# Rebalancing of the hit masks between ScalarE and VectorE, and a new schedule for the label dot products and the true-logit row at the end of the tile loop

A Trainium2 kernel in raw Bass, reviewed for correctness before it was run.

## The reference

~~~python
import numpy as np
import jax
import jax.numpy as jnp
def _softmax(x, axis=-1):
    return jax.nn.softmax(x, axis=axis)
def _gelu(x):
    return jax.nn.gelu(x, approximate=True)
def _silu(x):
    return jax.nn.silu(x)
def _sigmoid(x):
    return jax.nn.sigmoid(x)
def _layernorm(x, axis=-1, eps=1e-05):
    m = jnp.mean(x, axis=axis, keepdims=True)
    v = jnp.var(x, axis=axis, keepdims=True)
    return (x - m) / jnp.sqrt(v + eps)
def _scatter_add(tgt, idx, src, axis=0):
    return tgt.at[idx].add(src)
def _segment_sum(src, seg, n):
    return jax.ops.segment_sum(src, seg, n)
kernel_name = 'mk_rec_standalone_d1_rec_r8_748985'
def setup_inputs(seed: int=0):
    np.random.seed(seed)
    _w = jnp.asarray
    def _rec_inputs():
        import jax
        import jax.numpy as jnp
        _rk = jax.random.key(seed)
        r_movie_id = jax.random.randint(jax.random.fold_in(_rk, 1), (2048, 1), 145, 999883, jnp.int32)
        r_target_movie_id = jax.random.randint(jax.random.fold_in(_rk, 2), (2048, 1), 238, 999973, jnp.int32)
        return (r_movie_id, r_target_movie_id)
    r_movie_id, r_target_movie_id = _rec_inputs()
    def _L0_rec_setup():
        import jax, jax.numpy as jnp
        import numpy as np
        VOCAB = 125000
        EMBED = 64
        BATCH = 1024
        NUM_SAMPLED = 1024
        NEG_INF = -1000000000.0
        def _log_uniform_expected_count(ids, num_sampled, range_max):
            idsf = ids.astype(jnp.float32)
            p = (jnp.log(idsf + 2.0) - jnp.log(idsf + 1.0)) / jnp.log(float(range_max) + 1.0)
            return -jnp.expm1(num_sampled * jnp.log1p(-p))
        key = jax.random.key(seed)
        k1, k2, k3, k4, k5, k6 = jax.random.split(key, 6)
        movie_id = jax.random.randint(k1, (BATCH, 1), 0, VOCAB, dtype=jnp.int32)
        target_movie_id = jax.random.randint(k2, (BATCH, 1), 0, VOCAB, dtype=jnp.int32)
        sampled_ids = jax.random.randint(k3, (NUM_SAMPLED,), 0, VOCAB, dtype=jnp.int32)
        front_emb = jax.random.normal(k4, (VOCAB, EMBED), dtype=jnp.float32) * 0.05
        after_emb = jax.random.normal(k5, (VOCAB, EMBED), dtype=jnp.float32) * 0.05
        after_bias = jax.random.normal(k6, (VOCAB,), dtype=jnp.float32) * 0.05
        return {'movie_id': movie_id, 'target_movie_id': target_movie_id, 'sampled_ids': sampled_ids, 'front_emb': front_emb, 'after_emb': after_emb, 'after_bias': after_bias}
    _L0_rec_all = _L0_rec_setup()
    _L0_rec_in = {k: v for k, v in _L0_rec_all.items() if k in ('sampled_ids', 'front_emb', 'after_emb', 'after_bias')}
    del _L0_rec_all
    return {'r_movie_id': r_movie_id, 'r_target_movie_id': r_target_movie_id, 'L0_rec_sampled_ids': _L0_rec_in['sampled_ids'], 'L0_rec_front_emb': _L0_rec_in['front_emb'], 'L0_rec_after_emb': _L0_rec_in['after_emb'], 'L0_rec_after_bias': _L0_rec_in['after_bias']}
def reference(r_movie_id, r_target_movie_id, L0_rec_sampled_ids, L0_rec_front_emb, L0_rec_after_emb, L0_rec_after_bias):
    import jax
    import jax.numpy as jnp
    def _L0_rec_ref(movie_id, target_movie_id, sampled_ids, front_emb, after_emb, after_bias):
        import jax, jax.numpy as jnp
        import numpy as np
        VOCAB = 125000
        EMBED = 64
        BATCH = 1024
        NUM_SAMPLED = 1024
        NEG_INF = -1000000000.0
        def _log_uniform_expected_count(ids, num_sampled, range_max):
            idsf = ids.astype(jnp.float32)
            p = (jnp.log(idsf + 2.0) - jnp.log(idsf + 1.0)) / jnp.log(float(range_max) + 1.0)
            return -jnp.expm1(num_sampled * jnp.log1p(-p))
        inputs = front_emb[movie_id[:, 0]]
        labels = target_movie_id[:, 0]
        true_w = after_emb[labels]
        true_b = after_bias[labels]
        samp_w = after_emb[sampled_ids]
        samp_b = after_bias[sampled_ids]
        true_logits = jnp.sum(inputs * true_w, axis=-1) + true_b
        sampled_logits = jnp.einsum('bd,sd->bs', inputs, samp_w) + samp_b
        true_logits = true_logits - jnp.log(_log_uniform_expected_count(labels, NUM_SAMPLED, VOCAB))
        sampled_logits = sampled_logits - jnp.log(_log_uniform_expected_count(sampled_ids, NUM_SAMPLED, VOCAB))[None, :]
        hits = sampled_ids[None, :] == labels[:, None]
        sampled_logits = jnp.where(hits, sampled_logits + NEG_INF, sampled_logits)
        logits = jnp.concatenate([true_logits[:, None], sampled_logits], axis=1)
        loss = jax.nn.logsumexp(logits, axis=1) - logits[:, 0]
        return loss
    y = _L0_rec_ref(r_movie_id, r_target_movie_id, L0_rec_sampled_ids, L0_rec_front_emb, L0_rec_after_emb, L0_rec_after_bias)
    return y
_drawn_inputs = setup_inputs
def setup_inputs(seed=0):
    import zlib
    import numpy as np
    out = dict(_drawn_inputs(seed))
    spreads = {}
    factors = {'L0_rec_front_emb': 8.0, 'L0_rec_after_emb': 8.0, 'L0_rec_after_bias': 7.005}
    for name, (base, spread) in spreads.items():
        noise = np.random.default_rng([zlib.crc32(name.encode()), seed]).standard_normal(out[name].shape)
        drawn = base * np.exp(spread * noise) if base else spread * noise
        out[name] = jnp.asarray(drawn.astype(out[name].dtype))
    for name, factor in factors.items():
        out[name] = (out[name] * factor).astype(out[name].dtype)
    return out
~~~

## The kernel before

This version passed the check below.

~~~python
import math
import numpy as np
import concourse.bass as bass
from concourse import mybir
from concourse.alu_op_type import AluOpType as ALU
from contextlib import ExitStack
P = 128
VOCAB = 125000
EMBED = 64
AUG = EMBED + 1
SAMPLES = 1024
BATCH = 2048
SAMPLE_TILES = SAMPLES // P
TILES = BATCH // P
NEG_INF = -1e9
SLOTS = 3
X_GROUPS = [(0, 1), (1, 2)] + [(t, t + 2) for t in range(2, TILES, 2)]
ACT_MASKS = (0, 2, 4, 6, 8, 10, 12, 14, 15)
QUARTERS = 4
GROUP = 4
BANK = 512
CORR = SAMPLE_TILES + TILES
SQRT_HALF = 0.70710677
LOG_P = (0.070376836, -0.1151461, 0.116769984)
LOG_Q = (-0.12420141, 0.14249323, -0.16668057)
LOG_R = (0.20000714, -0.24999994, 0.3333333)
LN2_LOW, LN2_HIGH = -0.00021219444, 0.6933594
def log_uniform_loss(nc, ids, sample_row, front, after, out):
    f32, i32 = mybir.dt.float32, mybir.dt.int32
    ACT = mybir.ActivationFunctionType
    AX = mybir.AxisListType
    ctx = ExitStack()
    with ctx:
        def sb(name, shape, dt=f32):
            return ctx.enter_context(nc.sbuf_tensor(name, shape, dt))
        def sem(name):
            return ctx.enter_context(nc.semaphore(name))
        LAB = SAMPLE_TILES
        MOV = SAMPLE_TILES + TILES
        COLS = MOV + TILES
        id_cols = sb("id_cols", [P, COLS], i32)
        wrap = sb("wrap", [P, COLS])
        wrapped = sb("wrapped", [P, COLS])
        rows = sb("rows", [P, COLS], i32)
        label = sb("label", [P, TILES])
        neg_label = sb("neg_label", [P, TILES])
        sample_ids = sb("sample_ids", [P, SAMPLES], i32)
        ident = sb("ident", [P, P])
        big = sb("big", [P, 1])
        ln_big = sb("ln_big", [P, 1])
        w_rows = sb("w_rows", [P, SAMPLE_TILES, AUG])
        x_rows = sb("x_rows", [P, TILES, AUG])
        t_rows = sb("t_rows", [P, TILES, AUG])
        f32r = mybir.dt.float32r
        wT_high = sb("wT_high", [P, SAMPLES], f32r)
        wT_low = sb("wT_low", [P, SAMPLES], f32r)
        xT = sb("xT", [P, BATCH // P * P], f32r)
        b_cols = sb("b_cols", [P, SAMPLE_TILES])
        b_split = sb("b_split", [P, SAMPLE_TILES, 2], f32r)
        b_parts = sb("b_parts", [P, SAMPLES], f32r)
        ones = sb("ones", [P, P], f32r)
        masks = sb("masks", [P, TILES, SAMPLES])
        prod = sb("prod", [P, TILES, AUG])
        x12 = sb("x12", [P, 2 * CORR])
        expo = sb("expo", [P, 2 * CORR], i32)
        mant_i = sb("mant_i", [P, 2 * CORR], i32)
        small = sb("small", [P, 2 * CORR])
        expf = sb("expf", [P, 2 * CORR])
        mk = sb("mk", [P, 2 * CORR])
        r = sb("r", [P, 2 * CORR])
        r2 = sb("r2", [P, 2 * CORR])
        r3 = sb("r3", [P, 2 * CORR])
        pa = sb("pa", [P, 2 * CORR])
        pq = sb("pq", [P, 2 * CORR])
        pr = sb("pr", [P, 2 * CORR])
        half = sb("half", [P, 2 * CORR])
        logs = sb("logs", [P, 2 * CORR])
        diff = sb("diff", [P, CORR])
        tt = sb("tt", [P, CORR])
        ser = sb("ser", [P, CORR])
        et = sb("et", [P, CORR])
        quot = sb("quot", [P, CORR])
        sel = sb("sel", [P, CORR], i32)
        neg_id = sb("neg_id", [P, CORR])
        log_count = sb("log_count", [P, CORR])
        row_max = sb("row_max", [P, 2, TILES])
        sums = sb("sums", [P, TILES])
        dots = sb("dots", [P, TILES])
        top = sb("top", [P, TILES])
        shifted = sb("shifted", [P, 2, TILES])
        weights = sb("weights", [P, 2, TILES])
        total = sb("total", [P, TILES])
        log_total = sb("log_total", [P, TILES])
        loss = sb("loss", [P, TILES])
        psum = ctx.enter_context(nc.psum_tensor("psum", [P, 8, BANK], f32))
        def logits(t):
            return psum[:, 2 * (t % SLOTS):2 * (t % SLOTS) + 2, :].rearrange("p a n -> p (a n)")
        def x_bank(g):
            return 2 * SLOTS + g % 2
        def x_arrived(g):
            return sum(16 * (b - a) for a, b in X_GROUPS[g % 2:g + 1:2])
        def x_cols(g):
            a, b = X_GROUPS[g]
            return slice(a * P, b * P)
        ids_in = sem("ids_in")
        row_in = sem("row_in")
        rows_ok = sem("rows_ok")
        consts_ok = sem("consts_ok")
        ident_step = sem("ident_step")
        ident_ok = sem("ident_ok")
        labels_ok = sem("labels_ok")
        w_in = [sem(f"w_in{q}") for q in range(QUARTERS)]
        x_in = [sem(f"x_in{k}") for k in range(2)]
        t_in = [sem(f"t_in{k}") for k in range(GROUP)]
        step = sem("step")
        t_ready = sem("t_ready")
        et_ok = sem("et_ok")
        quot_ok = sem("quot_ok")
        log_count_ok = sem("log_count_ok")
        w_turned = sem("w_turned")
        wT_high_ok = sem("wT_high_ok")
        wT_low_ok = sem("wT_low_ok")
        b_split_ok = sem("b_split_ok")
        b_turned = sem("b_turned")
        b_parts_ok = sem("b_parts_ok")
        x_high_ok = sem("x_high_ok")
        x_turned = sem("x_turned")
        xT_ok = sem("xT_ok")
        logits_ok = sem("logits_ok")
        act_mask = sem("act_mask")
        act_square = sem("act_square")
        dve_mask = sem("dve_mask")
        max_ok = sem("max_ok")
        exp_ok = sem("exp_ok")
        dot_ok = sem("dot_ok")
        shifted_ok = sem("shifted_ok")
        weights_ok = sem("weights_ok")
        total_ok = sem("total_ok")
        log_ok = sem("log_ok")
        loss_ok = sem("loss_ok")
        out_ok = sem("out_ok")
        on_act = lambda t: t in ACT_MASKS
        act_masks = [t for t in range(TILES) if on_act(t)]
        dve_masks = [t for t in range(TILES) if not on_act(t)]
        block = ctx.enter_context(nc.Block())
        @block.sync
        def _(sp):
            sp.dma_start(id_cols[:, :], ids).then_inc(ids_in, 16)
            sp.dma_start(sample_ids[:, :], sample_row.rearrange("(a n) -> a n", a=1).to_broadcast([P, SAMPLES])).then_inc(row_in, 16)
            sp.wait_ge(loss_ok, 1)
            sp.dma_start(out.rearrange("(p t) -> p t", t=TILES), loss[:, :]).then_inc(out_ok, 16)
            sp.wait_ge(out_ok, 16)
        @block.gpsimd
        def _(pool):
            pool.memset(ident[:, :], 0.0).then_inc(ident_step, 1)
            pool.memset(x_rows[:, :, EMBED], 1.0).then_inc(consts_ok, 1)
            pool.memset(ones[:, :].bitcast(f32), 1.0).then_inc(consts_ok, 1)
            pool.memset(b_parts[:, :].bitcast(f32), 0.0).then_inc(consts_ok, 1)
            pool.wait_ge(ident_step, 1)
            pool.affine_select(out=ident[:, :], in_=ident[:, :], compare_op=ALU.not_equal, fill=1.0,
                               base=0, pattern=[[-1, P]], channel_multiplier=1).then_inc(ident_ok, 1)
            def gather(dst, table, col):
                return pool.indirect_dma_start(dst, None, table,
                                               bass.IndirectOffsetOnAxis(ap=rows[:, col:col + 1], axis=0))
            def x_group(g):
                if g >= 2:
                    pool.wait_ge(x_in[g % 2], x_arrived(g - 2))
                for t in range(*X_GROUPS[g]):
                    gather(x_rows[:, t, 0:EMBED], front, MOV + t).then_inc(x_in[g % 2], 16)
            def true_row(t):
                g, k = divmod(t, GROUP)
                if g:
                    pool.wait_ge(t_in[k], 16 * g)
                gather(t_rows[:, t, :], after, LAB + t).then_inc(t_in[k], 16)
            pool.wait_ge(rows_ok, 1)
            for j in range(SAMPLE_TILES):
                gather(w_rows[:, j, :], after, j).then_inc(w_in[j // 2], 16)
            for g in range(len(X_GROUPS)):
                x_group(g)
            for t in range(TILES):
                true_row(t)
        @block.tensor
        def _(pe):
            pe.wait_ge(ident_ok, 1)
            pe.wait_ge(consts_ok, 3)
            def turn_x(g):
                pe.wait_ge(x_in[g % 2], x_arrived(g))
                if g >= 2:
                    pe.wait_ge(xT_ok, g - 1)
                for i, t in enumerate(range(*X_GROUPS[g])):
                    m = nc.tensor.transpose(psum[0:EMBED, x_bank(g), i * P:(i + 1) * P], x_rows[:, t, 0:EMBED],
                                            ident[:, :])
                m.then_inc(x_turned, 1)
            def turn_w(q):
                pe.wait_ge(w_in[q], 32)
                for i in range(2):
                    m = nc.tensor.transpose(psum[0:EMBED, q, i * P:(i + 1) * P], w_rows[:, 2 * q + i, 0:EMBED],
                                            ident[:, :])
                m.then_inc(w_turned, 1)
            def turn_b(h):
                for i in range(4):
                    m = nc.tensor.transpose(psum[0:2, 4 + h, i * P:(i + 1) * P],
                                            b_split[:, 4 * h + i, :].bitcast(f32), ident[:, :])
                m.then_inc(b_turned, 1)
            def warm(n):
                for _ in range(n):
                    nc.tensor.matmul(psum[:, 7, :], ones[:, :], ones[:, 0:1].to_broadcast([P, BANK]), start=True, stop=True)
            for q in range(QUARTERS):
                turn_w(q)
                warm((2, 4, 4, 0)[q])
            pe.wait_ge(b_split_ok, 1)
            turn_b(0)
            turn_b(1)
            warm(1)
            turn_x(0)
            turn_x(1)
            def score(t):
                if t >= SLOTS:
                    pe.wait_ge(exp_ok, t - SLOTS + 1)
                for h in range(2):
                    part = slice(h * BANK, (h + 1) * BANK)
                    o = psum[:, 2 * (t % SLOTS) + h, :]
                    x = xT[:, t * P:(t + 1) * P]
                    nc.tensor.matmul(o, x, wT_high[:, part], start=True, stop=False)
                    nc.tensor.matmul(o, x, wT_low[:, part], start=False, stop=False)
                    m = nc.tensor.matmul(o, ones[:, :], b_parts[:, part], start=False, stop=True)
                m.then_inc(logits_ok, 1)
            pe.wait_ge(wT_low_ok, QUARTERS)
            pe.wait_ge(b_parts_ok, 2)
            for t in range(TILES):
                if t % 2 == 0 and 2 <= t < TILES - 2:
                    turn_x(t // 2 + 2)
                for g, (a, b) in enumerate(X_GROUPS):
                    if a == t:
                        pe.wait_ge(xT_ok, g + 1)
                score(t)
                if t == 0:
                    turn_x(2)
        @block.scalar
        def _(act):
            nc.scalar.preload_act_table_set("natural_log_exp_and_others")
            made = [0]
            def square(t):
                nc.scalar.activation(masks[:, t, :], sample_ids[:, :], ACT.Square,
                                     bias=neg_label[:, t:t + 1], scale=1.0).then_inc(act_square, 1)
            def hit(t):
                made[0] += 1
                act.wait_ge(act_square, made[0])
                nc.scalar.activation(masks[:, t, :], masks[:, t, :], ACT.Exp, bias=ln_big[:, 0:1],
                                     scale=-256.0).then_inc(act_mask, 1)
            act.wait_ge(consts_ok, 3)
            act.wait_ge(row_in, 16)
            act.wait_ge(labels_ok, 1)
            def copy_w(q):
                act.wait_ge(w_turned, q + 1)
                c = slice(2 * q * P, (2 * q + 2) * P)
                nc.scalar.copy(wT_high[0:EMBED, c], psum[0:EMBED, q, 0:2 * P])
                nc.scalar.copy(wT_high[EMBED:, c], psum[0:EMBED, q, 0:2 * P]).then_inc(wT_high_ok, 1)
            def copy_b(h):
                act.wait_ge(b_turned, h + 1)
                nc.scalar.copy(b_parts[0:2, h * BANK:(h + 1) * BANK], psum[0:2, 4 + h, :]).then_inc(b_parts_ok, 1)
            def negate_x(g):
                act.wait_ge(x_turned, g + 1)
                n = x_cols(g).stop - x_cols(g).start
                nc.scalar.mul(xT[0:EMBED, x_cols(g)], psum[0:EMBED, x_bank(g), 0:n], -1.0).then_inc(x_high_ok, 1)
            square(0)
            hit(0)
            square(2)
            copy_w(0)
            hit(2)
            act.wait_ge(t_ready, 1)
            nc.scalar.activation(et[:, :], tt[:, :], ACT.Exp, scale=-1.0).then_inc(et_ok, 1)
            copy_w(1)
            square(4)
            copy_w(2)
            act.wait_ge(quot_ok, 1)
            nc.scalar.activation(log_count[:, :], quot[:, :], ACT.Ln).then_inc(log_count_ok, 1)
            hit(4)
            copy_w(3)
            copy_b(0)
            copy_b(1)
            negate_x(0)
            negate_x(1)
            square(6)
            hit(6)
            negate_x(2)
            square(8)
            between = {0: (hit, 8), 1: (square, 10), 2: (hit, 10), 3: (square, 12), 4: (hit, 12), 5: (hit, 14), 6: (hit, 15)}
            behind = {4: (square, 14), 5: (square, 15)}
            def exps(t):
                act.wait_ge(max_ok, t + 1)
                nc.scalar.activation(logits(t), logits(t), ACT.Exp, bias=row_max[:, 0, t:t + 1], scale=-1.0,
                                     accum_out=sums[:, t:t + 1]).then_inc(exp_ok, 1)
            for u in range(TILES // 2):
                exps(2 * u)
                if u + 2 < TILES // 2:
                    negate_x(u + 3)
                if u in between:
                    make, t = between[u]
                    make(t)
                exps(2 * u + 1)
                if u in behind:
                    make, t = behind[u]
                    make(t)
            act.wait_ge(shifted_ok, 1)
            nc.scalar.activation(weights[:, :, :], shifted[:, :, :], ACT.Exp).then_inc(weights_ok, 1)
            act.wait_ge(total_ok, 1)
            nc.scalar.activation(log_total[:, :], total[:, :], ACT.Ln).then_inc(log_ok, 1)
        @block.vector
        def _(dve):
            done = [0]
            V = nc.vector
            def make_mask(t):
                V.scalar_tensor_tensor(masks[:, t, :], sample_ids[:, :], label[:, t:t + 1],
                                       big[:, 0:1].to_broadcast([P, SAMPLES]), ALU.is_equal,
                                       ALU.mult).then_inc(dve_mask, 1)
            def link(ins):
                done[0] += 1
                ins.then_inc(step, 1)
                dve.wait_ge(step, done[0])
            def lower_w(q):
                dve.wait_ge(wT_high_ok, q + 1)
                c = slice(2 * q * P, (2 * q + 2) * P)
                for half in (slice(0, EMBED), slice(EMBED, P)):
                    m = V.tensor_tensor(wT_low[half, c], psum[0:EMBED, q, 0:2 * P], wT_high[0:EMBED, c].bitcast(f32),
                                        ALU.subtract)
                m.then_inc(wT_low_ok, 1)
            def lower_x(g):
                dve.wait_ge(x_high_ok, g + 1)
                n = x_cols(g).stop - x_cols(g).start
                V.scalar_tensor_tensor(xT[EMBED:, x_cols(g)], psum[0:EMBED, x_bank(g), 0:n], -1.0,
                                       xT[0:EMBED, x_cols(g)].bitcast(f32), ALU.mult, ALU.subtract).then_inc(xT_ok, 1)
            dve.wait_ge(ids_in, 16)
            link(V.tensor_scalar(wrap[:, :], id_cols[:, :], 0.0, float(VOCAB), ALU.is_lt, ALU.mult))
            link(V.scalar_tensor_tensor(wrapped[:, :], id_cols[:, :], float(VOCAB - 1), wrap[:, :], ALU.min, ALU.add))
            V.tensor_scalar(rows[:, :], wrapped[:, :], 0.0, None, ALU.max).then_inc(rows_ok, 1)
            V.memset(big[:, :], -NEG_INF)
            V.memset(ln_big[:, :], math.log(-NEG_INF))
            V.tensor_scalar(label[:, :], id_cols[:, LAB:MOV], 1.0, None, ALU.mult)
            link(V.tensor_scalar(neg_label[:, :], id_cols[:, LAB:MOV], -1.0, None, ALU.mult))
            V.tensor_scalar(neg_id[:, :], id_cols[:, 0:CORR], 0.0, 3e38, ALU.min, ALU.mult).then_inc(labels_ok, 1)
            V.tensor_scalar(x12[:, 0:CORR], id_cols[:, 0:CORR], 1.0, None, ALU.add)
            link(V.tensor_scalar(x12[:, CORR:], id_cols[:, 0:CORR], 2.0, None, ALU.add))
            bits = x12[:, :].bitcast(i32)
            V.tensor_scalar(expo[:, :], bits, 23, None, ALU.logical_shift_right)
            link(V.tensor_scalar(mant_i[:, :], bits, 0x7fffff, 0x3f000000, ALU.bitwise_and, ALU.bitwise_or))
            m = mant_i[:, :].bitcast(f32)
            V.tensor_scalar(small[:, :], m, SQRT_HALF, None, ALU.is_lt)
            link(V.scalar_tensor_tensor(mk[:, :], m, SQRT_HALF, m, ALU.is_lt, ALU.mult))
            V.scalar_tensor_tensor(expf[:, :], expo[:, :], 126.0, small[:, :], ALU.subtract, ALU.subtract)
            link(V.scalar_tensor_tensor(r[:, :], m, 1.0, mk[:, :], ALU.subtract, ALU.add))
            V.tensor_scalar(pa[:, :], r[:, :], LOG_P[0], LOG_P[1], ALU.mult, ALU.add)
            V.tensor_scalar(pq[:, :], r[:, :], LOG_Q[0], LOG_Q[1], ALU.mult, ALU.add)
            V.tensor_scalar(pr[:, :], r[:, :], LOG_R[0], LOG_R[1], ALU.mult, ALU.add)
            link(V.tensor_tensor(r2[:, :], r[:, :], r[:, :], ALU.mult))
            V.tensor_tensor(pa[:, :], pa[:, :], r[:, :], ALU.mult)
            V.tensor_tensor(pq[:, :], pq[:, :], r[:, :], ALU.mult)
            V.tensor_tensor(pr[:, :], pr[:, :], r[:, :], ALU.mult)
            V.scalar_tensor_tensor(half[:, :], r2[:, :], -0.5, r[:, :], ALU.mult, ALU.add)
            link(V.tensor_tensor(r3[:, :], r2[:, :], r[:, :], ALU.mult))
            link(V.scalar_tensor_tensor(pa[:, :], pa[:, :], LOG_P[2], r3[:, :], ALU.add, ALU.mult))
            link(V.scalar_tensor_tensor(pa[:, :], pq[:, :], LOG_Q[2], pa[:, :], ALU.add, ALU.add))
            link(V.tensor_tensor(pa[:, :], pa[:, :], r3[:, :], ALU.mult))
            link(V.scalar_tensor_tensor(pa[:, :], pr[:, :], LOG_R[2], pa[:, :], ALU.add, ALU.add))
            link(V.tensor_tensor(pa[:, :], pa[:, :], r3[:, :], ALU.mult))
            link(V.scalar_tensor_tensor(pa[:, :], expf[:, :], LN2_LOW, pa[:, :], ALU.mult, ALU.add))
            link(V.tensor_tensor(half[:, :], half[:, :], pa[:, :], ALU.add))
            link(V.scalar_tensor_tensor(logs[:, :], expf[:, :], LN2_HIGH, half[:, :], ALU.mult, ALU.add))
            link(V.tensor_tensor(diff[:, :], logs[:, CORR:], logs[:, 0:CORR], ALU.subtract))
            log_range = math.log(VOCAB + 1.0)
            c = [SAMPLES / (n * log_range ** n) for n in range(1, 6)]
            link(V.tensor_scalar(tt[:, :], diff[:, :], c[4], c[3], ALU.mult, ALU.add))
            link(V.tensor_tensor(tt[:, :], tt[:, :], diff[:, :], ALU.mult))
            for n in (2, 1, 0):
                link(V.scalar_tensor_tensor(tt[:, :], tt[:, :], c[n], diff[:, :], ALU.add, ALU.mult))
            e = [(-1.0) ** n / math.factorial(n + 1) for n in range(7)]
            V.tensor_scalar(sel[:, :], tt[:, :], 0.5, None, ALU.is_lt).then_inc(t_ready, 1)
            link(V.tensor_scalar(ser[:, :], tt[:, :], e[6], e[5], ALU.mult, ALU.add))
            link(V.tensor_tensor(ser[:, :], ser[:, :], tt[:, :], ALU.mult))
            for n in (4, 3, 2, 1, 0):
                link(V.scalar_tensor_tensor(ser[:, :], ser[:, :], e[n], tt[:, :], ALU.add, ALU.mult))
            dve.wait_ge(et_ok, 1)
            link(V.tensor_scalar(quot[:, :], et[:, :], -1.0, 1.0, ALU.mult, ALU.add))
            link(V.copy_predicated(quot[:, :], sel[:, :], ser[:, :]))
            V.tensor_tensor(quot[:, :], quot[:, :], neg_id[:, :], ALU.add).then_inc(quot_ok, 1)
            def split_b():
                for q in range(QUARTERS):
                    dve.wait_ge(w_in[q], 32)
                dve.wait_ge(log_count_ok, 1)
                link(V.tensor_tensor(b_cols[:, :], log_count[:, 0:SAMPLE_TILES], w_rows[:, :, EMBED], ALU.subtract))
                link(V.tensor_copy(b_split[:, :, 0], b_cols[:, :]))
                V.tensor_tensor(b_split[:, :, 1], b_cols[:, :], b_split[:, :, 0].bitcast(f32), ALU.subtract).then_inc(b_split_ok, 1)
            lower_w(0)
            lower_w(1)
            split_b()
            lower_w(2)
            lower_w(3)
            dve.wait_ge(row_in, 16)
            make_mask(dve_masks[0])
            lower_x(0)
            lower_x(1)
            make_mask(dve_masks[1])
            def top_logit(t):
                dve.wait_ge(logits_ok, t + 1)
                if on_act(t):
                    dve.wait_ge(act_mask, act_masks.index(t) + 1)
                else:
                    dve.wait_ge(dve_mask, dve_masks.index(t) + 1)
                V.tensor_tensor_reduce(out=logits(t), in0=logits(t), in1=masks[:, t, :],
                                       scale=1.0, scalar=3e38, op0=ALU.add, op1=ALU.min,
                                       accum_out=row_max[:, 0, t:t + 1]).then_inc(max_ok, 1)
            def dot(t):
                g, k = divmod(t, GROUP)
                dve.wait_ge(x_in[(t // 2 + 1) % 2], x_arrived(t // 2 + 1))
                dve.wait_ge(t_in[k], 16 * (g + 1))
                V.tensor_tensor_reduce(out=prod[:, t, :], in0=x_rows[:, t, :], in1=t_rows[:, t, :],
                                       scale=1.0, scalar=0.0, op0=ALU.mult, op1=ALU.add,
                                       accum_out=dots[:, t:t + 1]).then_inc(dot_ok, 1)
            dots_at = {8: 1, 9: 2, 10: 2, 11: 2, 12: 2, 13: 2, 14: 1}
            dots_done = 0
            dve.wait_ge(consts_ok, 3)
            for t in range(TILES):
                if t == TILES - 1:
                    while dots_done < TILES:
                        dot(dots_done)
                        dots_done += 1
                    dve.wait_ge(dot_ok, TILES)
                    link(V.tensor_tensor(row_max[:, 1, :], log_count[:, SAMPLE_TILES:], dots[:, :], ALU.subtract))
                top_logit(t)
                if t % 2 and t // 2 + 2 < TILES // 2:
                    lower_x(t // 2 + 3)
                if t == 0:
                    lower_x(2)
                if t % 2 == 0 and t // 2 + 2 < len(dve_masks):
                    make_mask(dve_masks[t // 2 + 2])
                for _ in range(dots_at.get(t, 0)):
                    dot(dots_done)
                    dots_done += 1
            dve.wait_ge(max_ok, TILES)
            link(V.tensor_tensor(top[:, :], row_max[:, 0, :], row_max[:, 1, :], ALU.min))
            V.tensor_tensor(shifted[:, 0, :], top[:, :], row_max[:, 0, :], ALU.subtract)
            V.tensor_tensor(shifted[:, 1, :], top[:, :], row_max[:, 1, :], ALU.subtract).then_inc(shifted_ok, 1)
            dve.wait_ge(weights_ok, 1)
            dve.wait_ge(exp_ok, TILES)
            link(V.tensor_tensor(total[:, :], sums[:, :], weights[:, 0, :], ALU.mult))
            V.tensor_tensor(total[:, :], total[:, :], weights[:, 1, :], ALU.add).then_inc(total_ok, 1)
            dve.wait_ge(log_ok, 1)
            V.tensor_tensor(loss[:, :], log_total[:, :], shifted[:, 1, :], ALU.subtract).then_inc(loss_ok, 1)
def kernel(**inputs):
    import concourse.bacc as bacc
    from concourse.bass_utils import run_bass_kernel_spmd as run
    nc = bacc.Bacc("TRN2", target_bir_lowering=False, num_devices=1)
    got = {k: np.asarray(v) for k, v in inputs.items()}
    sampled = got["L0_rec_sampled_ids"]
    arrays = {
        "ids": np.concatenate([sampled.reshape(SAMPLE_TILES, P).T, got["r_target_movie_id"].reshape(P, TILES),
                               got["r_movie_id"].reshape(P, TILES)], axis=1),
        "sample_row": sampled,
        "front": got["L0_rec_front_emb"],
        "after": np.concatenate([got["L0_rec_after_emb"], got["L0_rec_after_bias"].reshape(VOCAB, 1)], axis=1),
    }
    arrays = {k: np.ascontiguousarray(a) for k, a in arrays.items()}
    args = [nc.dram_tensor(k, a.shape, mybir.dt.from_np(a.dtype), kind="ExternalInput").ap()
            for k, a in arrays.items()]
    out = nc.dram_tensor("out", (BATCH,), mybir.dt.float32, kind="ExternalOutput").ap()
    log_uniform_loss(nc, *args, out)
    return run(nc, [arrays], core_ids=[0]).results[0]["out"]
~~~

## The change

The edit shortens the tail of the tile loop. Tile 13's hit mask moves to ScalarE and tile 14's to VectorE, and ScalarE's square and hit steps are spread afresh around the exponentials. The last label dot products run after `top_logit(14)` and `top_logit(15)`, so the last of them no longer holds back the last maximum. The true-logit subtraction moves behind the loop, where one wait on `dot_ok` is meant to cover both the dots and the row maxima.

~~~diff
--- before.py
+++ after.py
@@ -14,9 +14,9 @@
 TILES = BATCH // P
 NEG_INF = -1e9
 SLOTS = 3
 X_GROUPS = [(0, 1), (1, 2)] + [(t, t + 2) for t in range(2, TILES, 2)]
-ACT_MASKS = (0, 2, 4, 6, 8, 10, 12, 14, 15)
+ACT_MASKS = (0, 2, 4, 6, 8, 10, 12, 13, 15)
 QUARTERS = 4
 GROUP = 4
 BANK = 512
 CORR = SAMPLE_TILES + TILES
@@ -284,10 +284,10 @@
             square(6)
             hit(6)
             negate_x(2)
             square(8)
-            between = {0: (hit, 8), 1: (square, 10), 2: (hit, 10), 3: (square, 12), 4: (hit, 12), 5: (hit, 14), 6: (hit, 15)}
-            behind = {4: (square, 14), 5: (square, 15)}
+            between = {0: (hit, 8), 1: (hit, 10), 2: (square, 12), 3: (square, 13), 4: (hit, 13), 5: (square, 15), 6: (hit, 15)}
+            behind = {0: (square, 10), 2: (hit, 12)}
             def exps(t):
                 act.wait_ge(max_ok, t + 1)
                 nc.scalar.activation(logits(t), logits(t), ACT.Exp, bias=row_max[:, 0, t:t + 1], scale=-1.0,
                                      accum_out=sums[:, t:t + 1]).then_inc(exp_ok, 1)
@@ -415,18 +415,12 @@
                 dve.wait_ge(t_in[k], 16 * (g + 1))
                 V.tensor_tensor_reduce(out=prod[:, t, :], in0=x_rows[:, t, :], in1=t_rows[:, t, :],
                                        scale=1.0, scalar=0.0, op0=ALU.mult, op1=ALU.add,
                                        accum_out=dots[:, t:t + 1]).then_inc(dot_ok, 1)
-            dots_at = {8: 1, 9: 2, 10: 2, 11: 2, 12: 2, 13: 2, 14: 1}
+            dots_at = {8: 1, 9: 2, 10: 2, 11: 2, 12: 2, 13: 2, 14: 4, 15: 1}
             dots_done = 0
             dve.wait_ge(consts_ok, 3)
             for t in range(TILES):
-                if t == TILES - 1:
-                    while dots_done < TILES:
-                        dot(dots_done)
-                        dots_done += 1
-                    dve.wait_ge(dot_ok, TILES)
-                    link(V.tensor_tensor(row_max[:, 1, :], log_count[:, SAMPLE_TILES:], dots[:, :], ALU.subtract))
                 top_logit(t)
                 if t % 2 and t // 2 + 2 < TILES // 2:
                     lower_x(t // 2 + 3)
                 if t == 0:
@@ -435,9 +429,10 @@
                     make_mask(dve_masks[t // 2 + 2])
                 for _ in range(dots_at.get(t, 0)):
                     dot(dots_done)
                     dots_done += 1
-            dve.wait_ge(max_ok, TILES)
+            dve.wait_ge(dot_ok, TILES)
+            link(V.tensor_tensor(row_max[:, 1, :], log_count[:, SAMPLE_TILES:], dots[:, :], ALU.subtract))
             link(V.tensor_tensor(top[:, :], row_max[:, 0, :], row_max[:, 1, :], ALU.min))
             V.tensor_tensor(shifted[:, 0, :], top[:, :], row_max[:, 0, :], ALU.subtract)
             V.tensor_tensor(shifted[:, 1, :], top[:, :], row_max[:, 1, :], ALU.subtract).then_inc(shifted_ok, 1)
             dve.wait_ge(weights_ok, 1)
~~~

## The check

The check is the build for the chip, then a run in the instruction-level simulator with its race detector on. The run must end, and the outputs must be finite and agree with the reference within bounds. The ways it can end:

A. it passes
B. a data race: two accesses to the same memory (SBUF, PSUM or DRAM) that nothing orders, a PSUM bank conflict among them
C. a semaphore race: a wait that different increments can meet, or an increment or clear that is not ordered with a wait and can change what the wait sees
D. deadlock or hang: instructions wait on each other for ever, whether the build finds the cycle, the simulator stops, or the run times out
E. NaN or inf turns up in an output or on the way
F. wrong values: finite, but they differ from the reference by more than the check allows
G. a read of memory that was never written or still holds another tile's data, or an access out of bounds
H. the build refuses the kernel: no space, an operand or instruction that the hardware rules do not allow, or a check of the builder such as low-precision accumulation
I. the chip stops the program with an error

## The review, before the run

The riskiest place is the removed `dve.wait_ge(max_ok, TILES)`. The `top` instruction reads all of `row_max[:, 0, :]`, which `top_logit` writes through `accum_out`. A same-engine read after write on VectorE needs a semaphore, as the Trainium skill's VectorE page says of the DRAIN.

The wait left in its place is `dve.wait_ge(dot_ok, TILES)`, and for that wait to cover the row maxima a dot must come after `top_logit(15)`. The counts in `dots_at` are 1+2+2+2+2+2+4 = 15 through t = 14, plus 1 at t = 15, which makes 16. `dot(15)` is therefore issued after `top_logit(15)`. Value 16 arrives only when `dot(15)` completes, and the in-order queue has finished `top_logit(15)` by then.

The earlier passing version already relies on such cover. `neg_id` increments `labels_ok`, which VectorE never waits on, and `sel` increments `t_ready`. Both are read later behind `link` waits of later instructions. The `link` around the subtraction adds another completed instruction before `top`.

**row_max row 1.** It is written after the loop and read by `top` behind `link`. ScalarE's `exps` reads only `row_max[:, 0, t:t + 1]`, so the bytes are disjoint. `log_count` was waited for in `split_b`.

**act_square counts.** Squares run in the order 0, 2, 4, 6, 8, 10, 12, 13, 15, and each precedes its hit.
- u=0: `hit(8)` waits 5, then `square(10)` behind.
- u=1: `hit(10)` waits 6.
- u=2: `square(12)`, then `hit(12)` behind, waits 7.
- u=3: `square(13)`; u=4: `hit(13)` waits 8.
- u=5: `square(15)`; u=6: `hit(15)` waits 9.

At every hit, exactly that many squares have been issued, so no wait can be met by a wrong increment.

**act_mask counts.** The hits follow the sorted order of `act_masks`, so `act_masks.index(t) + 1` gives 7, 8 and 9 for tiles 12, 13 and 15. This is right.

**dve_mask counts.** `dve_masks` is [1, 3, 5, 7, 9, 11, 14]. Two masks are made before the loop, and t = 0, 2, 4, 6, 8 make indices 2 to 6. Tile 14's mask is made at t = 8 and waited for as value 7. Each tile has its own `masks` slice, written by one engine, so nothing is reused.

**Deadlock.** `hit(12)` sits behind `exps(5)`, `hit(13)` behind `exps(8)` and `hit(15)` behind `exps(12)`. Each needs only earlier maxima.
- `negate_x(7)`, ahead of `hit(13)`, needs `turn_x(7)`. That follows `score(9)`, which needs `exp_ok` 7, and it needs `xT_ok` 6, which comes from `lower_x(5)` at t = 5.
- `negate_x(8)`, after `exps(10)`, needs `turn_x(8)`. That follows `score(11)`, which needs `exp_ok` 9, and it needs `xT_ok` 7, which comes from t = 7.
- `score(15)` needs `exp_ok` 13, which comes before `hit(15)` in ScalarE's order.
- The dots wait only on gathers, and Pool gates those on its own DMA semaphores. There is no cycle.

**PSUM.** The slot waits in `score` and the bank waits in `turn_x` are unchanged. The moved masks and the dots touch SBUF only. Banks 6 and 7 still pass from `turn_x` to `negate_x` to `lower_x`.

**Dot inputs.** `dot(15)` waits for group 8 on `x_in[0]` and for `t_in[3]` at 64. `prod` and `dots` have one slice per tile, and all 16 are written before the subtraction.

**Numerics.** Tile 13 now uses exp(ln 1e9 − 256·d²), which is about 1e9 on a hit and underflows to 0 otherwise. Nine other masks already ran this way. Tile 14 uses the exact comparison. The final formula is the same.

**Tail.** `shifted_ok`, `weights_ok`, `exp_ok` at 16, `total_ok` and `log_ok` are unchanged. The build sees no new instruction form.

The place that deserves the least trust is the `dot_ok` wait standing in for `max_ok`. It holds only because `dot(15)` comes after `top_logit(15)`, and it does.

Chances: A 94%, B 3%, C 0.5%, D 1%, E 0.3%, F 0.7%, G 0.2%, H 0.2%, I 0.1%.

Forecast: A.

## The result

The version passed the check.

## An earlier try

An earlier version of this change deadlocked:

~~~text
DeadlockException: Deadlock detected!
simulate(): machine quiescent with 11 timeline(s) still parked — deadlock:
  core 0 I-499: parked on SemWait { wait: SyncWait { sync_type: semaphore, id: 138, ant_name: Some("shifted_ok"), wait_mode: sem_ge_imm, wait_value: Some(1), wait_reg: None }, receive_overhead_ns: 8 }
  core 0 I-501: parked on DeviceAcquire { device: Engine { engine: Activation, component: WAIT_STAGE }, role: OTHER, parts: DeviceParts { mask: 65535, mode: 0 } }
  core 0 I-55: parked on SemWait { wait: SyncWait { sync_type: semaphore, id: 142, ant_name: Some("loss_ok"), wait_mode: sem_ge_imm, wait_value: Some(1), wait_reg: None }, receive_overhead_ns: 0 }
  core 0 I-731: parked on SemWait { wait: SyncWait { sync_type: semaphore, id: 137, ant_name: Some("dot_ok"), wait_mode: sem_ge_imm, wait_value: Some(16), wait_reg: None }, receive_overhead_ns: 7 }
  core 0 I-733: parked on DeviceAcquire { device: Engine { engine: DVE, component: WAIT_STAGE }, role: OTHER, parts: DeviceParts { mask: 65535, mode: 0 } }
  core 0 I-735: parked on DeviceAcquire { device: Engine { engine: DVE, component: WAIT_STAGE }, role: OTHER, parts: DeviceParts { mask: 65535, mode: 0 } }
[cut]
~~~

From that version to this one:

~~~diff
--- before.py
+++ after.py
@@ -285,8 +285,8 @@
             hit(6)
             negate_x(2)
             square(8)
-            between = {0: (hit, 8), 1: (hit, 10), 2: (square, 12), 3: (hit, 12), 4: (square, 13), 5: (hit, 13), 6: (hit, 15)}
-            behind = {0: (square, 10), 5: (square, 15)}
+            between = {0: (hit, 8), 1: (hit, 10), 2: (square, 12), 3: (square, 13), 4: (hit, 13), 5: (square, 15), 6: (hit, 15)}
+            behind = {0: (square, 10), 2: (hit, 12)}
             def exps(t):
                 act.wait_ge(max_ok, t + 1)
                 nc.scalar.activation(logits(t), logits(t), ACT.Exp, bias=row_max[:, 0, t:t + 1], scale=-1.0,
@@ -416,7 +416,7 @@
                 V.tensor_tensor_reduce(out=prod[:, t, :], in0=x_rows[:, t, :], in1=t_rows[:, t, :],
                                        scale=1.0, scalar=0.0, op0=ALU.mult, op1=ALU.add,
                                        accum_out=dots[:, t:t + 1]).then_inc(dot_ok, 1)
-            dots_at = {8: 1, 9: 2, 10: 2, 11: 2, 12: 2, 13: 2, 14: 2, 15: 2}
+            dots_at = {8: 1, 9: 2, 10: 2, 11: 2, 12: 2, 13: 2, 14: 4, 15: 1}
             dots_done = 0
             dve.wait_ge(consts_ok, 3)
             for t in range(TILES):
~~~

## Which parts matter

Each of these was run through the same check:

- the change without its part at lines 18 to 18 (from `ACT_MASKS = (0, 2, 4, 6, 8, 10, 12, 14, 15)`) of the kernel before: failed with a data race ("RaceCondition: Single-core race (core 0) / WRITE(masks) without proper synchronization with prior op WRITE(masks) which is Activation instruction #41, but this WRITE is only synchronized with Activation instructions through #40. / Prior Instruction I-470 : ACT Activation out=[dt.float32@masks_set+13312:[[16384, 128], [1, 1024]]] in=[dt.int32@sample_ids_set:[[1024, 128], [1, 1024]], dt.float32@neg_label_set+13:[[16, 128], [1, 1]], 1, 0] func=ActivationFunctionType.Square  update:S[act_square]++1")
- the change without its part at lines 423 to 428 (from `if t == TILES - 1:`) of the kernel before: was refused by the build ("IndexError: index 16 for dimension 1 is out of range [0, 16) for [128, 16, 65]. Note bass does not support negative indexing. /   line 467, in kernel: log_uniform_loss(nc, *args, out) /   line 309, in log_uniform_loss: @block.vector")
- the change without its part at lines 439 to 439 (from `dve.wait_ge(max_ok, TILES)`) of the kernel before: read memory that it had not written, or went out of bounds ("RuntimeError: Attempt to read data for sbuf tensor row_max (id: 50) accessed memory that's uninitialized")

## Why

**Dot counts.** `dots_at` gives 1 + 2+2+2+2+2 + 4 + 1 = 16, so 16 dots increment `dot_ok` and `dve.wait_ge(dot_ok, TILES)` can be met. The kernel before listed only 12 in its table. Its `while dots_done < TILES:` loop supplied the missing four, so the table did not need to be complete. With that loop gone, the sum must be exactly 16.

Two runs fix this from both sides.
- The earlier try listed 1 + 7 × 2 = 15 dots. Its log shows a wait on `dot_ok` at 16 still parked. All 15 increments come before that wait in VectorE's code and none comes after it. The increments of `shifted_ok` and `loss_ok` stand behind it on the same queue, so ScalarE and the sync engine wait for VectorE. This is a shortfall, not a cycle.
- With the old block kept, the `while` loop brings `dots_done` to 16 at t = 15. The table's last entry then asks for dot 16, and the build refuses it: "index 16 for dimension 1 is out of range [0, 16)".

**`row_max`, row 1.** The moved `link(V.tensor_tensor(row_max[:, 1, :], ...))` is now its only writer, and `top` reads it behind that link. With this part left out, row 1 has no writer, and the simulator reported an uninitialised read of `row_max`.

**`row_max`, row 0.** The wait on `max_ok` at 16 is gone from VectorE. `dot(15)` is issued after `top_logit(15)`, and the subtraction after both. Each carries a semaphore that VectorE waits on before `top`. The kernel before used the same kind of cover: `small` has no semaphore, yet `expf` reads it behind `link` on the later `mk`. The race detector accepted the new form.

**Mask ownership.** `ACT_MASKS` decides which engine's semaphore `top_logit` waits on and what is in `dve_masks`. ScalarE's tables name their tiles separately, so the two must agree. Here ScalarE makes 13 and VectorE makes 14, through `make_mask(dve_masks[6])` at t = 8.

With the old tuple, `dve_masks[6]` is 13 and both engines write that slice. The reported prior write is at offset 13312 = 13 × 1024, ScalarE's Square for tile 13. Counting ScalarE's activations, copies and multiplies from the start makes `negate_x(6)` number 40 and `square(13)` number 41. VectorE has waited for `negate_x(6)` in `lower_x(6)` at t = 7, but for nothing later. That fits "only synchronized with Activation instructions through #40".

**ScalarE's own order.** Each `hit` comes after its `square`, and `made[0]` equals the number of squares issued by then. The hits follow the order of `act_masks`, so `act_masks.index(t) + 1` names the right increment. Swapping tiles 13 and 15 in ScalarE's tables, squares and hits both, would let the maximum of tile 13 start on a mask not yet made (not run).

**What is not settled.** Between the earlier try and this version both ScalarE's tables and `dots_at` changed. The log and the count of 15 point to the dots. ScalarE was parked on `shifted_ok`, which stands after all its exponentials and hits, so its earlier order had run through. Neither difference was run alone. Whether the `link` on the subtraction would cover row 0 with `dot(15)` ahead of `top_logit(15)` was not run. No timing is shown, so the shorter tail is unproven.

## On a chip

The Trainium skill's VectorE page says that an operation which also writes out its accumulator runs as two instructions, a main one and an accumulator read. Nothing shown says whether the `dot_ok` increment on a chip follows the second one, and the new tail leans on that wait for `dots`. No chip run and no timing is shown.

## The review in hindsight

The forecast was right. The deciding step was the sum over `dots_at`, 1+2+2+2+2+2+4 = 15 through t = 14 and 16 in all. The earlier try failed on exactly that sum. The tallies of `act_square`, `act_mask` and `dve_mask` closed the mask handover, where the run with the old tuple raced.

The printed terms match the table: it has five 2s, from t = 9 to t = 13, and 1 + 10 + 4 is 15.

The closing line "It holds only because `dot(15)` comes after `top_logit(15)`" is right of the `dot_ok` wait alone; the order of row 0 does not rest on that wait alone. The review itself notes that the `link` on the subtraction adds another completed instruction before `top`. That subtraction is issued after `top_logit(15)` as well, so it gives a second cover of the kind `small` and `mk` already use. A version resting on that cover alone was not run.

## What to carry to other kernels

When a catch-all loop is removed and a hand-written schedule table takes over, add up the table against the wait it feeds: here 15 parked the machine, and one dot too many was refused by the build. When work moves between engines, check that the tuple naming the owner and the tables issuing the work list the same tiles, or a slice can be written by both engines or by neither. When a wait is dropped, name the later instruction on the same compute engine's in-order queue whose awaited semaphore covers the old producer; DMAs on one queue need not complete in order. When an initialising write moves, keep the deletion and the new place together, or its reader finds unwritten memory.
